# A change to a kernel

A Trainium2 kernel in raw Bass. Each change is traced through the code before it is run; then its result is given, and at the end why.

## The inputs

From the reference program:

~~~python
kernel_name = 'mk_conv_seq_d2_conv_nchw64_r2_2a6a9c'
~~~

The reference program's inputs, by name, type and shape:

~~~text
x: float32 [8, 32, 128, 128]
L0_conv_conv_w: float32 [72, 32]
L0_conv_bn_gamma: float32 [72]
L0_conv_bn_beta: float32 [72]
L0_conv_bn_mean: float32 [72]
L0_conv_bn_var: float32 [72]
L0_conv_lamb_l: float32 [32]
L0_conv_lamb_h: float32 [32]
L0_conv_inside_all: float32 [32, 1, 1]
L1_conv_w1: float32 [32, 32, 20, 20]
~~~

## The kernel

This version passes the check below.

~~~python
from contextlib import ExitStack
import numpy as np
import concourse.bass as bass
from concourse import mybir
N, C, H = 8, 32, 128
MODES = 20
GROUPS, TAPS = 8, 9
J, Q, S = 4, 3, 2
SQ = S * Q
PLANE = SQ * MODES
HALFP = Q * MODES
HALF = 33
NW = 2 * HALF
NF = MODES + 1
TRIPLES = 12
BPAD = 32
REACH = 4
LOWER = 12
SLOTS = 12
EDGE = SLOTS - 1
LANES = MODES + 1
MAIN = EDGE * LANES
NTAB = MAIN + 9
FILTERS = GROUPS * TAPS
KROWS = FILTERS + 2
FREQ = ([2, 1, 0, 19, 18, 3, 4, 5, 15, 16, 17], [6, 7, 8, 12, 13, 14, 9, 10, 11, None, None])
FORWARD = ((2, -1), (5, 1), (0, 1), (6, 1))
MIRROR = ((2, 1), (10, -1), (5, -1), (8, -1))
DC_SLOT = 2
O_LT = 0
O_RU = O_LT + 2 * 64
O_BT = O_RU + 4 * 64
O_L = O_BT + N * N
O_EYE = O_L + 6 * 64
O_EX = O_EYE + 4 * C
O_TW = O_EX + J * PLANE
O_LH = O_TW + NW
O_TURN = O_LH + 3 * H
NC128 = O_TURN + S * Q * C
P_TAB = 0
P_OWN = 4 * NTAB
P_LH = P_OWN + 3 * C
P_BN = P_LH + 3 * C
NPAR = P_BN + 4
def frequency(s, j, q):
    a = min(Q * j + q, MODES // 2)
    return a if s == 0 else (MODES - a) % MODES
def column(s, b):
    return b if s == 0 else (MODES - b) % MODES
def channel_order():
    return np.array([2 * (g * 8 + t * 4 + i) + e for t in range(2) for g in range(2)
                     for e in range(2) for i in range(4)])
def gaussian():
    k = np.exp(-0.5 * np.arange(-REACH, REACH + 1, dtype=np.float32) ** 2)
    return (k / k.sum()).astype(np.float64)
def blur_matrix(n):
    k = gaussian()
    m = np.zeros((n, n))
    for o in range(n):
        for i in range(2 * REACH + 1):
            m[o, min(max(o + i - REACH, 0), n - 1)] += k[i]
    return m
def constants():
    th = 2 * np.pi / H
    h = np.arange(H)
    edge = np.zeros((2, H))
    edge[0, 1], edge[0, H - 1] = 1, -1
    edge[1, H - 2], edge[1, 0] = 1, -1
    taps = [(di, dj) for di in (-1, 0, 1) for dj in (-1, 0, 1)]
    lt = np.zeros((H, 2, 32))
    for half in range(2):
        for k, a in enumerate(FREQ[half]):
            if a is not None:
                lt[:, 0, half * SLOTS + k] = np.cos(th * a * h)
                lt[:, 1, half * SLOTS + k] = np.sin(th * a * h)
        lt[:, 0, half * SLOTS + EDGE] = edge[half]
    lt = np.tile(lt.reshape(H // 2, 2 * 64), (2, 1))
    ru = np.zeros((2, H, 2, 32))
    for lane in range(LANES):
        c, sn = np.cos(th * (lane % MODES) * h), np.sin(th * (lane % MODES) * h)
        ru[0, :, 0, lane], ru[1, :, 0, lane] = c, -sn
        ru[0, :, 1, lane], ru[1, :, 1, lane] = -sn, -c
    for e in range(2):
        ru[0, :, 0, LANES + e] = edge[e]
        ru[1, :, 1, LANES + e] = edge[e]
    ru = ru.reshape(2, 4, 32, 64).transpose(0, 2, 1, 3).reshape(64, 4 * 64)
    ru = np.tile(ru, (2, 1))
    ls = np.zeros((2, 2, 32, 6, 2, 32 * 2))
    for half in range(2):
        for ri in range(2):
            unit = 1 if ri == 0 else 1j
            for dj in (-1, 0, 1):
                for b in range(MODES):
                    eb = np.exp(1j * th * b)
                    terms = [(b, unit * eb ** dj)]
                    if ri == 0 and dj:
                        terms.append((LANES, 1) if dj < 0 else (LANES + 1, eb))
                    for lane, z in terms:
                        w = z * np.conj(eb)
                        f = (np.real(z), w.imag, -w.real) if half == 0 else (w.imag, np.real(z), -np.imag(z))
                        for k in range(3):
                            ls[half, ri, lane, dj + 1, 0, k * MODES + b] = f[k]
            unit = 1 if ri == 0 else -1j
            for di in (-1, 0, 1):
                for e in range(2):
                    for k0, a in enumerate(FREQ[half]):
                        if a is None:
                            continue
                        ea = np.exp(1j * th * a)
                        z = unit * ea ** di
                        w = z * np.conj(ea)
                        f = (np.real(z), w.imag, -w.real) if e == 0 else (w.imag, np.real(z), -np.imag(z))
                        for k in range(3):
                            ls[half, ri, e * EDGE + k0, 3 + di + 1, 1, k * MODES + a] = f[k]
    lsum = np.stack([ls[..., i, 0 if i < 3 else 1, :] for i in range(6)], -2).reshape(128, 6 * 64)
    eye = np.zeros((2, 2, C, 2, 2, C))
    for half in range(2):
        for sign in range(2):
            eye[half, :, :, half, sign, :] = np.eye(C) * (1 - 2 * sign)
    eye = eye.reshape(128, 4 * C)
    phi = lambda a: np.array([1, np.cos(th * a), np.sin(th * a)])
    ex = np.zeros((128, J, 2, Q, MODES))
    for j in range(J):
        half, (at, step) = j // 2, FORWARD[j]
        for q in range(Q):
            a0 = FREQ[half][at + step * q]
            for b0 in range(MODES):
                for (a, b), sign in (((a0, b0), (1, 1)), (((MODES - a0) % MODES, (MODES - b0) % MODES), (-1, 1))):
                    for k in range(3):
                        for pl in range(2):
                            ex[k * MODES + b, j, pl, q, b0] += sign[pl] * phi(a)[k]
                            ex[64 + k * MODES + a, j, pl, q, b0] += sign[pl] * phi(b)[k]
    ex = ex.reshape(128, J * PLANE)
    tab = np.zeros((KROWS, 2, 2, NTAB))
    for half in range(2):
        for k0, a in enumerate(FREQ[half]):
            if a is None:
                continue
            for lane in range(LANES):
                b = lane % MODES
                ea, eb = np.exp(1j * th * a), np.exp(1j * th * b)
                g = 1 - 1j * np.conj(ea) * np.conj(eb)
                at = k0 * LANES + lane
                for t, (di, dj) in enumerate(taps):
                    z = g * ea ** di * eb ** dj
                    tab[t:FILTERS:TAPS, half, 0, at] = z.real
                    tab[t:FILTERS:TAPS, half, 1, at] = -z.imag
                tab[FILTERS, half, 0, at], tab[FILTERS, half, 1, at] = g.real, -g.imag
                if a == 0 and b == 0:
                    tab[FILTERS + 1, half, 0, at] = 1
        for t, (di, dj) in enumerate(taps):
            if di == (-1, 1)[half]:
                tab[t:FILTERS:TAPS, half, :, MAIN + dj + 1] = 1
            if dj:
                tab[t:FILTERS:TAPS, half, :, MAIN + 3 + (0 if dj < 0 else 3) + di + 1] = 1
    kept = np.concatenate([np.arange(HALF), np.arange(H - HALF, H)])
    tw = np.zeros((2, 2, BPAD, H))
    for b in range(MODES):
        tw[0, 0, b], tw[0, 1, b] = np.cos(th * h * b), -np.sin(th * h * (b + 1))
        tw[1, 0, b], tw[1, 1, b] = -np.sin(th * h * b), -np.cos(th * h * (b + 1))
    rows = blur_matrix(H)
    tw = (tw.reshape(128, H) @ rows.T)[:, kept] * (0.5 / (H * H))
    tw[:, HALF] = 0
    lh = np.zeros((3, 128, H))
    for s in range(3):
        for a in range(MODES + 1):
            lh[s, s * NF + a] = rows @ np.cos(th * h * a)
            lh[s, 64 + s * NF + a] = rows @ np.sin(th * h * a)
    wide = np.zeros((128, NC128), np.float32)
    order = np.arange(C).reshape(C // 2, 2).T.reshape(-1)
    wide[:, O_LT:O_RU] = lt
    wide[:, O_RU:O_BT] = ru
    wide[:, O_BT:O_L] = blur_matrix(N).T.reshape(1, -1)
    wide[:, O_L:O_EYE] = lsum
    wide[:, O_EYE:O_EX] = eye
    wide[:, O_EX:O_TW] = ex
    wide[:, O_TW:O_LH] = tw
    wide[:, O_LH:O_TURN] = lh.reshape(3, 128, H // 2, 2).transpose(1, 0, 3, 2).reshape(128, -1)
    for s in range(S):
        for q in range(Q):
            at = O_TURN + (s * Q + (q if s == 0 else Q - 1 - q)) * C
            wide[q * C:(q + 1) * C, at:at + C] = blur_matrix(C).T[:, order]
    narrow = np.zeros((KROWS, P_LH), np.float32)
    narrow[:, P_TAB:P_OWN] = tab.reshape(KROWS, -1)
    group = channel_order() // (C // GROUPS)
    narrow[:FILTERS, P_OWN:P_OWN + C] = (np.arange(FILTERS) // TAPS)[:, None] == group[None]
    narrow[FILTERS, P_OWN + C:P_OWN + 2 * C] = 1
    narrow[FILTERS + 1, P_OWN + 2 * C:P_LH] = -1
    return wide, narrow
def hartley_conv_kernel(nc, x, wide, narrow, conv_wt, mix_w, out):
    fp32 = mybir.dt.float32
    ALU = mybir.AluOpType
    ACT = mybir.ActivationFunctionType
    HC = C // 2
    RING = 3
    def view(ap, *dims):
        return bass.AP(tensor=ap.tensor, offset=ap.offset, ap=[ap.ap[0], *[list(d) for d in dims]])
    def from_(n, least):
        return not isinstance(n, int) or n >= least
    ctx = ExitStack()
    with ctx:
        def sb(name, shape):
            return ctx.enter_context(nc.sbuf_tensor(name, shape, fp32))
        def sem(name):
            return ctx.enter_context(nc.semaphore(name))
        x_ring = sb("x_ring", [128, RING, HC, 2, H])
        k_wide = sb("k_wide", [128, NC128])
        k_tab = sb("k_tab", [KROWS, NPAR])
        conv_sb = sb("conv_sb", [C, FILTERS])
        w_sb = sb("w_sb", [128, S * Q * MODES, C])
        y_sb = sb("y_sb", [128, 2, 8, 4, 32])
        spec = sb("spec", [128, 2, SLOTS, 32])
        prod = sb("prod", [128, 2, EDGE, LANES])
        edges = sb("edges", [128, 6, 32])
        edges_t = sb("edges_t", [128, 6, C])
        basis = sb("basis", [128, C])
        bn = sb("bn", [KROWS, 6])
        gain = sb("gain", [KROWS, 3, C])
        gmask = sb("gmask", [KROWS, C])
        lf = sb("lf", [96, 1])
        kb = sb("kb", [KROWS, C])
        parts = sb("parts", [128, 2, 2, HALFP])
        spread = sb("spread", [128, N, PLANE])
        acc = sb("acc", [128, N, PLANE])
        idle = sb("idle", [128, 256])
        mixin = sb("mixin", [128, HALFP, J, 3, N])
        mixed = sb("mixed", [Q * C, N, S * J, BPAD])
        modes = sb("modes", [128, 2, (C + 2) * NF + 1])
        cols = sb("cols", [128, 2, TRIPLES, NW])
        rows = sb("rows", [128, 2, C // 2, 2, H])
        ps = ctx.enter_context(nc.psum_tensor("ps", [128, 8, 512], fp32))
        tables_in, turn_in, filter_in, sums_in, rest_in = map(
            sem, ("tables_in", "turn_in", "filter_in", "sums_in", "rest_in"))
        weights_in = [sem(f"weights_in{i}") for i in range(2)]
        x_in = [sem(f"x_in{i}") for i in range(2 * RING)]
        idle_ready, cleared = sem("idle_ready"), sem("cleared")
        s1_done, y_out, s2_done, spec_out = map(sem, ("s1_done", "y_out", "s2_done", "spec_out"))
        setup, root_done, logit_done, lf_done, kb_done, coef_done = map(
            sem, ("setup", "root_done", "logit_done", "lf_done", "kb_done", "coef_done"))
        edge_done, edges_out, prod_done, basis_done, basis_out, sums_done, parts_done = map(
            sem, ("edge_done", "edges_out", "prod_done", "basis_done", "basis_out", "sums_done", "parts_done"))
        spread_done, acc_done, last_share = map(sem, ("spread_done", "acc_done", "last_share"))
        zeroed, mixin_dve, mixin_act, mix_done, mixed_act, mixed_dve = map(
            sem, ("zeroed", "mixin_dve", "mixin_act", "mix_done", "mixed_act", "mixed_dve"))
        gaps_zero, turned, modes_act, modes_dve, t_done, cols_act, cols_dve = map(
            sem, ("gaps_zero", "turned", "modes_act", "modes_dve", "t_done", "cols_act", "cols_dve"))
        f_done, rows_act, rows_dve = map(sem, ("f_done", "rows_act", "rows_dve"))
        out_done = [sem(f"out_done{i}") for i in range(2)]
        B_Z, B_COEF, B_SMALL = 4, 6, 7
        AT_LOGIT, AT_BASIS, AT_SUM = 0, 16, 64
        B_T, B_F = 3, (5, 6, 7)
        B_TURN, B_MIX = 1, 5
        def const(offset, *dims):
            return view(k_wide[:, offset:offset + 1], *dims)
        block = ctx.enter_context(nc.Block())
        CHUNKS = [(s, r, 6 if s == 0 else 5) for s in range(3) for r in range(2)]
        PLACED = (1, 1, 2, 2, 3, 3)
        ROUND = 3
        @block.sync
        def _(sp):
            by_pair = x.rearrange("n (i e) (k r) w -> n (e k) i (r w)", e=2, r=2)
            def load(n, g):
                u = n % RING
                if n >= RING:
                    sp.wait_ge(s1_done, 2 * (n - RING) + g + 1)
                sp.dma_start(x_ring[:, u, 8 * g:8 * g + 8, :, :].rearrange("p i r w -> p i (r w)"),
                             by_pair[n, :, 8 * g:8 * g + 8, :]).then_inc(x_in[2 * u + g], 16)
            load(0, 0)
            sp.dma_start(k_wide[:, O_RU:O_BT], wide[:, O_RU:O_BT]).then_inc(turn_in, 16)
            load(0, 1)
            load(1, 0)
            sp.dma_start(k_tab[:, :], narrow).then_inc(filter_in, 16)
            sp.dma_start(conv_sb[:, :], conv_wt).then_inc(filter_in, 16)
            load(1, 1)
            sp.dma_start(k_wide[:, O_BT:O_TW], wide[:, O_BT:O_TW]).then_inc(sums_in, 16)
            load(2, 0)
            load(2, 1)
            part = S * Q * MODES // 2
            for n in range(3, N):
                for g in range(2):
                    load(n, g)
                if n < 5:
                    cut = slice((n - 3) * part, (n - 2) * part)
                    sp.dma_start(w_sb[:, cut, :], mix_w[:, cut, :]).then_inc(weights_in[n - 3], 16)
                if n == 5:
                    sp.dma_start(k_wide[:, O_TW:], wide[:, O_TW:]).then_inc(rest_in, 16)
            to_pair = out.rearrange("n (k g) h w -> n k (g h w)", g=2).rearrange("n k (q e) -> n q k e", e=2 * H)
            def store(n, u):
                for s in range(3):
                    sp.wait_ge(rows_act, n * ROUND + PLACED[2 * s])
                    sp.wait_ge(rows_dve, n * ROUND + PLACED[2 * s])
                    pairs = to_pair[bass.ds(n, 1), :, s:HC:3, :].rearrange("a q k e -> q (a k) e")
                    sp.dma_start(pairs, rows[:, u, s:HC:3, :, :].rearrange("q k r w -> q k (r w)")
                                 ).then_inc(out_done[u], 16)
            for n in range(2):
                store(n, n)
            with sp.Fori(1, N // 2) as it:
                for u in range(2):
                    store(it * 2 + u, u)
            for u in range(2):
                sp.wait_ge(out_done[u], 48 * (N // 2))
        @block.tensor
        def _(pe):
            def keep_busy(count):
                for _ in range(count):
                    nc.tensor.matmul(ps[:, 0, 0:256], idle[:, 0:128], idle[:, :], start=True, stop=True)
            def stage1(n, g):
                u = n % RING
                pe.wait_ge(x_in[2 * u + g], 16 * (n // RING + 1))
                if n > 0:
                    pe.wait_ge(y_out, 2 * (n - 1) + g + 1)
                for r in range(2):
                    for e in range(2):
                        rows_in = slice(64 * e, 64 * e + 64)
                        for t in range(2):
                            last = nc.tensor.matmul(ps[64 * t:64 * t + 64, 2 * g + e, :],
                                                    k_wide[rows_in, O_LT + 64 * r:O_LT + 64 * r + 64],
                                                    x_ring[rows_in, u, 8 * g + 4 * t:8 * g + 4 * t + 4, r, :],
                                                    start=(r == 0), stop=(r == 1))
                last.then_inc(s1_done, 1)
            def stage2(n, g):
                if n == 0 and g == 0:
                    pe.wait_ge(turn_in, 16)
                pe.wait_ge(y_out, 2 * n + g + 1)
                if n > 0 and g == 0:
                    pe.wait_ge(spec_out, n)
                for block_w in range(4):
                    for t in range(2):
                        rows_in = slice(64 * t, 64 * t + 64)
                        for half in range(2):
                            last = nc.tensor.matmul(
                                view(ps[64 * half:64 * half + 64, B_Z + t, 8 * g:8 * g + 1], (1, 8), (16, SLOTS)),
                                k_wide[rows_in, O_RU + 64 * block_w:O_RU + 64 * block_w + 64],
                                y_sb[rows_in, g, :, block_w, half * SLOTS:(half + 1) * SLOTS],
                                start=(block_w == 0), stop=(block_w == 3))
                last.then_inc(s2_done, 1)
            def logits(n):
                if n == 0:
                    pe.wait_ge(filter_in, 32)
                pe.wait_ge(spec_out, n + 1)
                if n > 0:
                    pe.wait_ge(parts_done, n)
                nc.tensor.matmul(ps[0:FILTERS, B_SMALL, AT_LOGIT:AT_LOGIT + 1], conv_sb[:, :],
                                 spec[0:C, n % 2, DC_SLOT, 0:1], start=True, stop=True).then_inc(logit_done, 1)
            def coefficients(n):
                pe.wait_ge(kb_done, n + 1)
                if n > 0:
                    pe.wait_ge(prod_done, n)
                for quad in range(4):
                    last = nc.tensor.matmul(ps[32 * quad:32 * quad + 32, B_COEF, 0:NTAB], kb[:, :],
                                            k_tab[:, P_TAB + quad * NTAB:P_TAB + (quad + 1) * NTAB],
                                            start=True, stop=True)
                last.then_inc(coef_done, 1)
            def edge_sums(n):
                if n == 0:
                    pe.wait_ge(sums_in, 16)
                pe.wait_ge(edges_out, n + 1)
                for k in range(3):
                    for side in range(2):
                        i = 3 * side + k
                        last = nc.tensor.matmul(ps[64 * side:64 * side + 64, B_SMALL, AT_BASIS:AT_BASIS + C],
                                                const(O_L + 64 * i, (1, 64)), edges_t[:, i, :],
                                                start=(k == 0), stop=(k == 2))
                last.then_inc(basis_done, 1)
            def mode_sums(n):
                pe.wait_ge(prod_done, n + 1)
                pe.wait_ge(basis_out, n + 1)
                u = n % 2
                def out_at(j, lo, hi):
                    return ps[32 * j:32 * j + 32, B_SMALL, AT_SUM + lo:AT_SUM + hi]
                def plus_minus(half, sign):
                    return const(O_EYE + (half * 2 + sign) * C, (1, C))
                for j in range(J):
                    at, step = FORWARD[j]
                    nc.tensor.matmul(out_at(j, 0, PLANE), plus_minus(j // 2, 0),
                                     view(prod[:, u, at, 0:1], (0, 2), (step * LANES, Q), (1, MODES)),
                                     start=True, stop=False)
                for pl in range(2):
                    for j in range(J):
                        at, step = MIRROR[j]
                        nc.tensor.matmul(out_at(j, pl * HALFP, (pl + 1) * HALFP), plus_minus(j // 2, 1 - pl),
                                         view(prod[:, u, at, MODES:MODES + 1], (step * LANES, Q), (-1, MODES)),
                                         start=False, stop=False)
                for j in range(J):
                    last = nc.tensor.matmul(out_at(j, 0, PLANE), basis[:, :], const(O_EX + j * PLANE, (1, PLANE)),
                                            start=False, stop=True)
                last.then_inc(sums_done, 1)
            pe.wait_ge(idle_ready, 1)
            keep_busy(6)
            pe.wait_ge(tables_in, 16)
            for n in range(N):
                stage1(n, 0)
                if n > 1:
                    edge_sums(n - 2)
                if n > 0:
                    stage2(n - 1, 1)
                if n > 1:
                    mode_sums(n - 2)
                stage1(n, 1)
                if n > 0:
                    logits(n - 1)
                stage2(n, 0)
                if n > 0:
                    coefficients(n - 1)
            stage2(N - 1, 1)
            edge_sums(N - 2)
            mode_sums(N - 2)
            logits(N - 1)
            keep_busy(2)
            coefficients(N - 1)
            keep_busy(3)
            edge_sums(N - 1)
            mode_sums(N - 1)
            pe.wait_ge(rest_in, 16)
            keep_busy(8)
            for half in weights_in:
                pe.wait_ge(half, 16)
            pe.wait_ge(mixin_dve, 1)
            pe.wait_ge(mixin_act, 1)
            for b in range(MODES):
                for q in range(Q):
                    at = (b % 8) * 2 * J * N
                    for s in range(S):
                        last = nc.tensor.matmul(
                            view(ps[q * C:(q + 1) * C, B_MIX + b // 8, at:at + 1], (1, 2 * J * N)),
                            w_sb[:, (s * Q + q) * MODES + b, :],
                            mixin[:, q * MODES + b, :, 1 - s:3 - s, :], start=(s == 0), stop=(s == 1))
                if b % 8 == 7 or b == MODES - 1:
                    last.then_inc(mix_done, 1)
            def turn(n):
                if from_(n, 1):
                    pe.wait_ge(modes_act, n)
                    pe.wait_ge(modes_dve, n)
                for s in range(S):
                    for j in range(J):
                        here = [q for q in range(Q) if (Q * j + q <= MODES // 2 if s == 0
                                                        else 0 < Q * j + q < MODES // 2)]
                        a = Q * j + here[0] if s == 0 else MODES - (Q * j + here[-1])
                        first = here[0] if s == 0 else Q - 1 - here[-1]
                        size = len(here) * C
                        for quad in range(4):
                            to = a + quad % 2
                            bank, slot = (0, to) if to < LOWER else (1, to - LOWER)
                            last = nc.tensor.matmul(
                                ps[32 * quad:32 * quad + 32, B_TURN + bank, slot * C:slot * C + size],
                                mixed[:, n, s * J + j, :],
                                k_wide[0:Q * C, O_TURN + (s * Q + first) * C:O_TURN + (s * Q + first) * C + size],
                                start=True, stop=True)
                last.then_inc(turned, 1)
            def await_modes(n):
                pe.wait_ge(modes_act, n + 1)
                pe.wait_ge(modes_dve, n + 1)
                if from_(n, 1):
                    pe.wait_ge(cols_act, n)
                    pe.wait_ge(cols_dve, n)
            def to_columns(n, u):
                for t in range(TRIPLES):
                    first = t // 6 * HC + t % 6 * 3
                    for half in (slice(0, 64), slice(64, 128)):
                        last = nc.tensor.matmul(ps[half, B_T + t // 6, (t % 6) * NW:(t % 6 + 1) * NW],
                                                modes[half, u, first * NF:first * NF + 64],
                                                k_wide[half, O_TW:O_TW + NW], start=True, stop=True)
                    if t in (5, TRIPLES - 1):
                        last.then_inc(t_done, 1)
            def to_rows(n, u, part, next_columns=False):
                if part == 0:
                    pe.wait_ge(cols_act, n + 1)
                    pe.wait_ge(cols_dve, n + 1)
                for k in range(3 * part, 3 * part + 3):
                    s, r, nt = CHUNKS[k]
                    if k >= 3:
                        pe.wait_ge(rows_dve if k % 2 == 0 else rows_act, n * ROUND + PLACED[k - 3])
                    elif from_(n, 1):
                        pe.wait_ge(rows_dve if k % 2 == 0 else rows_act, (n - 1) * ROUND + PLACED[k + 3])
                    if k == 2 and next_columns:
                        await_modes(n + 1)
                    for g in range(2):
                        last = nc.tensor.matmul(ps[64 * g:64 * g + 64, B_F[k % 3], 0:nt * NW],
                                                const(O_LH + s * H + r * H // 2, (1, H // 2)),
                                                cols[:, u, 6 * g:6 * g + nt, :], start=True, stop=True)
                    last.then_inc(f_done, 1)
            keep_busy(2)
            pe.wait_ge(gaps_zero, 1)
            pe.wait_ge(mixed_dve, 1)
            pe.wait_ge(mixed_act, 1)
            turn(0)
            keep_busy(2)
            await_modes(0)
            to_columns(0, 0)
            turn(1)
            for n in range(N):
                to_rows(n, n % 2, 0, next_columns=n + 1 < N)
                if n + 1 < N:
                    to_columns(n + 1, (n + 1) % 2)
                if n + 2 < N:
                    turn(n + 2)
                to_rows(n, n % 2, 1)
        def place_modes(copy, bank, u):
            lo, size = (0, LOWER) if bank == 0 else (LOWER, NF - LOWER)
            return copy(view(modes[:, u, lo:lo + 1], (NF, C), (1, size)),
                        view(ps[:, B_TURN + bank, 0:1], (1, C), (C, size)))
        def place_rows(copy, k, u):
            s, r, nt = CHUNKS[k]
            return copy(view(rows[:, u, s, r, 0:1], (3 * 2 * H, nt), (H - HALF, 2), (1, HALF)),
                        view(ps[:, B_F[k % 3], 0:1], (NW, nt), (HALF, 2), (1, HALF)))
        def unmix(copy, bank):
            b0, nb = bank * 8, min(8, MODES - bank * 8)
            copy(view(mixed[:, 0, 0, b0:b0 + 1], (BPAD, J), (S * J * BPAD, N), (1, nb)),
                 view(ps[0:Q * C, B_MIX + bank, 0:1], (2 * N, J), (1, N), (2 * J * N, nb)))
            skip = 0
            if bank == 0:
                skip = 1
                copy(view(mixed[:, 0, J, 0:1], (BPAD, J), (S * J * BPAD, N)),
                     view(ps[0:Q * C, B_MIX, N:N + 1], (2 * N, J), (1, N)))
            first, at = MODES - b0 - skip, N + skip * 2 * J * N
            return copy(view(mixed[:, 0, J, first:first + 1], (BPAD, J), (S * J * BPAD, N), (-1, nb - skip)),
                        view(ps[0:Q * C, B_MIX + bank, at:at + 1], (2 * N, J), (1, N), (2 * J * N, nb - skip)))
        def place_parts(copy, j):
            part = slice(C * j, C * j + C)
            return copy(view(mixin[part, 0, j, 0, 0:1], (N, 2), (J * 3 * N, Q * MODES), (1, N)),
                        view(acc[part, 0, 0:1], (Q * MODES, 2), (1, Q * MODES), (PLANE, N)))
        def place_minus_odd(j):
            part = slice(C * j, C * j + C)
            return nc.scalar.mul(view(mixin[part, 0, j, 2, 0:1], (J * 3 * N, Q * MODES), (1, N)),
                                 view(acc[part, 0, 0:1], (1, Q * MODES), (PLANE, N)), -1.0)
        @block.scalar
        def _(act):
            act.dma_start(k_wide[:, O_LT:O_RU], wide[:, O_LT:O_RU]).then_inc(tables_in, 16)
            def filters(n):
                act.wait_ge(logit_done, n + 1)
                nc.scalar.activation(lf[0:FILTERS, :], ps[0:FILTERS, B_SMALL, AT_LOGIT:AT_LOGIT + 1], ACT.Tanh,
                                     bias=bn[0:FILTERS, 5:6], scale=bn[0:FILTERS, 4:5]).then_inc(lf_done, 1)
                act.wait_ge(lf_done, n + 1)
                if n > 0:
                    act.wait_ge(coef_done, n)
                nc.scalar.mul(kb[:, :], gmask[:, :], lf[0:KROWS, :]).then_inc(kb_done, 1)
            def keep_basis(n):
                act.wait_ge(basis_done, n + 1)
                if n > 0:
                    act.wait_ge(sums_done, n)
                nc.scalar.copy(basis[:, :], ps[:, B_SMALL, AT_BASIS:AT_BASIS + C]).then_inc(basis_out, 1)
            def keep_parts(n):
                act.wait_ge(sums_done, n + 1)
                if n > 1:
                    act.wait_ge(acc_done, n - 1)
                nc.scalar.copy(view(parts[:, n % 2, 0, 0:1], (1, PLANE)),
                               ps[:, B_SMALL, AT_SUM:AT_SUM + PLANE]).then_inc(parts_done, 1)
            act.wait_ge(setup, 1)
            nc.scalar.activation(bn[:, 1:2], bn[:, 0:1], ACT.Sqrt).then_inc(root_done, 1)
            act.wait_ge(setup, 4)
            for n in range(N):
                if n > 0:
                    keep_basis(n - 1)
                    keep_parts(n - 1)
                filters(n)
            keep_basis(N - 1)
            keep_parts(N - 1)
            act.wait_ge(last_share, 1)
            act.wait_ge(zeroed, 2)
            for j in range(J):
                last = place_minus_odd(j)
            last.then_inc(mixin_act, 1)
            act.wait_ge(mix_done, 1)
            unmix(nc.scalar.copy, 0)
            act.wait_ge(mix_done, 3)
            unmix(nc.scalar.copy, 2).then_inc(mixed_act, 1)
            def modes_step(n, u):
                act.wait_ge(turned, n + 1)
                if from_(n, 2):
                    act.wait_ge(t_done, n * 2 - 2)
                place_modes(nc.scalar.copy, 0, u).then_inc(modes_act, 1)
            def cols_step(n, u):
                act.wait_ge(t_done, n * 2 + 1)
                nc.scalar.copy(cols[:, u, 0:6, :], ps[:, B_T, 0:6 * NW]).then_inc(cols_act, 1)
            def rows_step(n, u, it, chunks):
                if from_(it, 1) and chunks[0] < 3:
                    act.wait_ge(out_done[u], it * 48)
                for k in chunks:
                    act.wait_ge(f_done, n * 6 + k + 1)
                    place_rows(nc.scalar.copy, k, u).then_inc(
                        rows_act, 1)
            def write_step(n, u, it):
                rows_step(n, u, it, (0, 2))
                cols_step(n + 1, 1 - u)
                modes_step(n + 2, u)
                rows_step(n, u, it, (4,))
            modes_step(0, 0)
            cols_step(0, 0)
            modes_step(1, 1)
            for n in (0, 1):
                write_step(n, n, 0)
            with act.Fori(1, N // 2 - 1) as it:
                for u in range(2):
                    write_step(it * 2 + u, u, it)
            rows_step(N - 2, 0, N // 2 - 1, (0, 2))
            cols_step(N - 1, 1)
            rows_step(N - 2, 0, N // 2 - 1, (4,))
            rows_step(N - 1, 1, N // 2 - 1, (0, 2, 4))
        @block.vector
        def _(dve):
            tt = nc.vector.tensor_tensor
            nc.vector.memset(idle[:, :], 0.5).then_inc(idle_ready, 1)
            nc.vector.memset(lf[:, :], 1.0)
            nc.vector.memset(edges[:, :, :], 0.0).then_inc(cleared, 1)
            def turn_rows(n, g):
                dve.wait_ge(s1_done, 2 * n + g + 1)
                if n > 0:
                    dve.wait_ge(s2_done, 2 * (n - 1) + g + 1)
                nc.vector.transpose(view(y_sb[:, g, 0, 0, 0:1], (1, 1024)),
                                    view(ps[:, 2 * g, 0:1], (1, 1024))).then_inc(y_out, 1)
            def turn_columns(n):
                dve.wait_ge(s2_done, 2 * n + 2)
                if n > 1:
                    dve.wait_ge(prod_done, n - 1)
                nc.vector.transpose(view(spec[:, n % 2, 0, 0:1], (1, SLOTS * 32)),
                                    view(ps[:, B_Z, 0:1], (16, SLOTS), (512, 2), (1, 16))).then_inc(spec_out, 1)
            def products(n):
                u = n % 2
                dve.wait_ge(coef_done, n + 1)
                dve.wait_ge(spec_out, n + 1)
                if n > 0:
                    dve.wait_ge(edges_out, n)
                else:
                    dve.wait_ge(cleared, 1)
                tt(edges[:, 0:3, 0:LANES + 2], view(spec[:, u, EDGE, 0:1], (0, 3), (1, LANES + 2)),
                   view(ps[:, B_COEF, MAIN:MAIN + 1], (1, 3), (0, LANES + 2)), ALU.mult)
                tt(view(edges[:, 3, 0:1], (32, 3), (EDGE, 2), (1, EDGE)),
                   view(spec[:, u, 0, LANES:LANES + 1], (0, 3), (1, 2), (32, EDGE)),
                   view(ps[:, B_COEF, MAIN + 3:MAIN + 4], (1, 3), (3, 2), (0, EDGE)), ALU.mult).then_inc(edge_done, 1)
                dve.wait_ge(edge_done, n + 1)
                if n > 0:
                    dve.wait_ge(basis_done, n)
                nc.vector.transpose(view(edges_t[:, 0, 0:1], (1, 6 * 32)),
                                    view(edges[:, 0, 0:1], (1, 6 * 32))).then_inc(edges_out, 1)
                if n > 1:
                    dve.wait_ge(sums_done, n - 1)
                tt(prod[:, u, :, :], spec[:, u, 0:EDGE, 0:LANES],
                   view(ps[:, B_COEF, 0:1], (LANES, EDGE), (1, LANES)), ALU.mult).then_inc(prod_done, 1)
            turn_rows(0, 0)
            turn_rows(0, 1)
            dve.wait_ge(filter_in, 32)
            def bn_at(i):
                return k_tab[:, P_BN + i:P_BN + i + 1]
            def row_of(i):
                return k_tab[:, P_LH + i * C:P_LH + (i + 1) * C]
            def own(i):
                return k_tab[:, P_OWN + i * C:P_OWN + (i + 1) * C]
            nc.vector.tensor_scalar(bn[:, 0:1], bn_at(3), 1e-5, None, ALU.add).then_inc(setup, 1)
            nc.vector.scalar_tensor_tensor(gain[:, 0, :], row_of(2), 1.0, row_of(0), op0=ALU.add, op1=ALU.mult)
            tt(gain[:, 1, :], row_of(2), row_of(0), ALU.mult)
            nc.vector.scalar_tensor_tensor(gain[:, 2, :], row_of(1), 1.0, own(1), op0=ALU.add,
                                           op1=ALU.mult).then_inc(setup, 1)
            dve.wait_ge(setup, 2)
            tt(gain[:, 0, :], gain[:, 0, :], own(0), ALU.mult)
            tt(gain[:, 1, :], gain[:, 1, :], own(2), ALU.mult)
            dve.wait_ge(root_done, 1)
            nc.vector.reciprocal(bn[:, 2:3], bn[:, 1:2]).then_inc(setup, 1)
            dve.wait_ge(setup, 3)
            tt(bn[:, 3:4], bn[:, 2:3], bn_at(0), ALU.mult)
            tt(gmask[:, :], gain[:, 0, :], gain[:, 1, :], ALU.add).then_inc(cleared, 1)
            dve.wait_ge(cleared, 2)
            tt(gmask[:, :], gmask[:, :], gain[:, 2, :], ALU.add)
            nc.vector.tensor_scalar(bn[:, 4:5], bn[:, 3:4], 1.0 / (H * H), None, ALU.mult)
            tt(bn[:, 0:1], bn[:, 3:4], bn_at(2), ALU.mult).then_inc(cleared, 1)
            dve.wait_ge(cleared, 3)
            tt(bn[:, 5:6], bn_at(1), bn[:, 0:1], ALU.subtract).then_inc(setup, 1)
            for n in range(1, N):
                turn_rows(n, 0)
                turn_columns(n - 1)
                turn_rows(n, 1)
                products(n - 1)
            turn_columns(N - 1)
            products(N - 1)
            dve.wait_ge(acc_done, N - 1)
            dve.wait_ge(parts_done, N)
            share = blur_matrix(N)[:, N - 1]
            for k in np.flatnonzero(share):
                last = nc.vector.scalar_tensor_tensor(
                    acc[:, int(k), :], view(parts[:, 1, 0, 0:1], (1, PLANE)), float(share[k]), acc[:, int(k), :],
                    op0=ALU.mult, op1=ALU.add)
            last.then_inc(last_share, 1)
            dve.wait_ge(last_share, 1)
            dve.wait_ge(zeroed, 2)
            for j in range(J):
                last = place_parts(nc.vector.tensor_copy, j)
            last.then_inc(mixin_dve, 1)
            for quad in range(4):
                bank, slot = (1, NF - 1 - LOWER) if quad % 2 == 0 else (0, 0)
                last = nc.vector.memset(ps[32 * quad:32 * quad + 32, B_TURN + bank, slot * C:slot * C + C], 0.0)
            last.then_inc(gaps_zero, 1)
            dve.wait_ge(mix_done, 2)
            unmix(nc.vector.tensor_copy, 1).then_inc(mixed_dve, 1)
            def modes_step(n, u):
                dve.wait_ge(turned, n + 1)
                if from_(n, 2):
                    dve.wait_ge(t_done, n * 2 - 2)
                place_modes(nc.vector.tensor_copy, 1, u).then_inc(modes_dve, 1)
            def cols_step(n, u):
                dve.wait_ge(t_done, n * 2 + 2)
                nc.vector.tensor_copy(cols[:, u, 6:TRIPLES, :],
                                      ps[:, B_T + 1, 0:(TRIPLES - 6) * NW]).then_inc(cols_dve, 1)
            def rows_step(n, u, it, chunks):
                if from_(it, 1) and chunks[0] < 3:
                    dve.wait_ge(out_done[u], it * 48)
                for k in chunks:
                    dve.wait_ge(f_done, n * 6 + k + 1)
                    place_rows(nc.vector.tensor_copy, k, u).then_inc(
                        rows_dve, 1)
            def write_step(n, u, it):
                rows_step(n, u, it, (1,))
                cols_step(n + 1, 1 - u)
                modes_step(n + 2, u)
                rows_step(n, u, it, (3, 5))
            modes_step(0, 0)
            cols_step(0, 0)
            modes_step(1, 1)
            for n in (0, 1):
                write_step(n, n, 0)
            with dve.Fori(1, N // 2 - 1) as it:
                for u in range(2):
                    write_step(it * 2 + u, u, it)
            rows_step(N - 2, 0, N // 2 - 1, (1,))
            cols_step(N - 1, 1)
            rows_step(N - 2, 0, N // 2 - 1, (3, 5))
            rows_step(N - 1, 1, N // 2 - 1, (1, 3, 5))
        @block.gpsimd
        def _(pool):
            tt = nc.gpsimd.tensor_tensor
            nc.gpsimd.memset(mixin[:, :, :, :, :], 0.0)
            nc.gpsimd.memset(mixed[:, :, :, :], 0.0).then_inc(zeroed, 1)
            nc.gpsimd.memset(modes[:, :, :], 0.0)
            nc.gpsimd.memset(rows[:, :, :, :, :], 0.0).then_inc(zeroed, 1)
            pool.wait_ge(sums_in, 16)
            def spread_step(n):
                pool.wait_ge(parts_done, n + 1)
                lo = max(n - REACH, 0)
                src = view(parts[:, n % 2, 0, 0:1], (0, N - lo), (1, PLANE))
                weight = const(O_BT + n * N + lo, (1, N - lo), (0, PLANE))
                if n == 0:
                    tt(acc[:, :, :], src, weight, ALU.mult).then_inc(acc_done, 1)
                    return
                pool.wait_ge(acc_done, n)
                tt(spread[:, lo:, :], src, weight, ALU.mult).then_inc(spread_done, 1)
                pool.wait_ge(spread_done, n)
                tt(acc[:, lo:, :], acc[:, lo:, :], spread[:, lo:, :], ALU.add).then_inc(acc_done, 1)
            for n in range(N - 1):
                spread_step(n)
def kernel(**inputs):
    import concourse.bacc as bacc
    from concourse.bass_utils import run_bass_kernel_spmd
    wide, narrow = constants()
    order = channel_order()
    w1 = np.asarray(inputs["L1_conv_w1"])[order]
    a_at = np.array([[[frequency(s, j, q) for q in range(Q)] for s in range(S)] for j in range(J)])
    b_at = np.array([[column(s, b) for b in range(MODES)] for s in range(S)])
    mix_w = w1[:, :, a_at[:, :, :, None], b_at[None, :, None, :]]
    mix_w = mix_w.transpose(2, 0, 3, 4, 5, 1).reshape(J * C, S * Q * MODES, C)
    mix_w = np.ascontiguousarray(mix_w)
    def per_channel(a):
        return np.broadcast_to(np.asarray(a).reshape(C)[order], (KROWS, C))
    def per_filter(a):
        a = np.asarray(a).reshape(FILTERS, 1)
        return np.concatenate([a, a[:KROWS - FILTERS]], 0)
    narrow = np.concatenate(
        [narrow] + [per_channel(inputs[f"L0_conv_{k}"]) for k in ("lamb_l", "lamb_h", "inside_all")]
        + [per_filter(inputs[f"L0_conv_bn_{k}"]) for k in ("gamma", "beta", "mean", "var")], 1)
    arrays = {
        "x": np.ascontiguousarray(inputs["x"]),
        "wide": wide,
        "narrow": np.ascontiguousarray(narrow, dtype=np.float32),
        "conv_wt": np.ascontiguousarray(np.asarray(inputs["L0_conv_conv_w"]).T[order]),
        "mix_w": mix_w,
    }
    nc = bacc.Bacc("TRN2", target_bir_lowering=False, num_devices=1)
    args = [nc.dram_tensor(k, a.shape, mybir.dt.from_np(a.dtype), kind="ExternalInput").ap()
            for k, a in arrays.items()]
    out = nc.dram_tensor("out", (N, C, H, H), mybir.dt.float32, kind="ExternalOutput").ap()
    hartley_conv_kernel(nc, *args, out)
    result = run_bass_kernel_spmd(nc, [arrays], core_ids=[0])
    return result.results[0]["out"]
~~~

## The check

Each version is built for the chip and then run in the instruction-level simulator with its race detector on. The run must end, and the outputs must be finite and agree with the reference within bounds. A version can fail by a data race, a semaphore race, a deadlock, NaN or inf, wrong values, a read of memory that it has not written, or a refusal by the build. The simulator fills memory that was never written with NaN and refuses most reads of bytes that still belong to an earlier tile.

## Change 1, to the kernel above

~~~diff
--- before.py
+++ after.py
@@ -248,13 +248,12 @@
         out_done = [sem(f"out_done{i}") for i in range(2)]
         B_Z, B_COEF, B_SMALL = 4, 6, 7
         AT_LOGIT, AT_BASIS, AT_SUM = 0, 16, 64
-        B_T, B_F = 3, (5, 6, 7)
+        B_T, B_F = 3, ((0, 5), (6, 7))
         B_TURN, B_MIX = 1, 5
         def const(offset, *dims):
             return view(k_wide[:, offset:offset + 1], *dims)
         block = ctx.enter_context(nc.Block())
         CHUNKS = [(s, r, 6 if s == 0 else 5) for s in range(3) for r in range(2)]
-        PLACED = (1, 1, 2, 2, 3, 3)
         ROUND = 3
         @block.sync
         def _(sp):
@@ -287,8 +286,8 @@
             to_pair = out.rearrange("n (k g) h w -> n k (g h w)", g=2).rearrange("n k (q e) -> n q k e", e=2 * H)
             def store(n, u):
                 for s in range(3):
-                    sp.wait_ge(rows_act, n * ROUND + PLACED[2 * s])
-                    sp.wait_ge(rows_dve, n * ROUND + PLACED[2 * s])
+                    sp.wait_ge(rows_act, n * ROUND + s + 1)
+                    sp.wait_ge(rows_dve, n * ROUND + s + 1)
                     pairs = to_pair[bass.ds(n, 1), :, s:HC:3, :].rearrange("a q k e -> q (a k) e")
                     sp.dma_start(pairs, rows[:, u, s:HC:3, :, :].rearrange("q k r w -> q k (r w)")
                                  ).then_inc(out_done[u], 16)
@@ -462,23 +461,26 @@
                                                 k_wide[half, O_TW:O_TW + NW], start=True, stop=True)
                     if t in (5, TRIPLES - 1):
                         last.then_inc(t_done, 1)
-            def to_rows(n, u, part, next_columns=False):
-                if part == 0:
+            def to_rows(n, u, s):
+                pair = n * ROUND + s
+                if s == 0:
                     pe.wait_ge(cols_act, n + 1)
                     pe.wait_ge(cols_dve, n + 1)
-                for k in range(3 * part, 3 * part + 3):
-                    s, r, nt = CHUNKS[k]
-                    if k >= 3:
-                        pe.wait_ge(rows_dve if k % 2 == 0 else rows_act, n * ROUND + PLACED[k - 3])
-                    elif from_(n, 1):
-                        pe.wait_ge(rows_dve if k % 2 == 0 else rows_act, (n - 1) * ROUND + PLACED[k + 3])
-                    if k == 2 and next_columns:
-                        await_modes(n + 1)
+                if pair >= 2:
+                    pe.wait_ge(rows_act, pair - 1)
+                    pe.wait_ge(rows_dve, pair - 1)
+                nt = CHUNKS[2 * s][2]
+                banks = B_F[(u + s) % 2]
+                for step in range(2):
                     for g in range(2):
-                        last = nc.tensor.matmul(ps[64 * g:64 * g + 64, B_F[k % 3], 0:nt * NW],
-                                                const(O_LH + s * H + r * H // 2, (1, H // 2)),
-                                                cols[:, u, 6 * g:6 * g + nt, :], start=True, stop=True)
-                    last.then_inc(f_done, 1)
+                        for r in range(2):
+                            at = 64 * (step ^ r)
+                            last = nc.tensor.matmul(ps[64 * g:64 * g + 64, banks[r], 0:nt * NW],
+                                                    k_wide[at:at + 64, O_LH + s * H + r * 64:O_LH + s * H + r * 64 + 64],
+                                                    cols[at:at + 64, u, 6 * g:6 * g + nt, :],
+                                                    start=(step == 0), stop=(step == 1))
+                            if step == 1 and g == 1:
+                                last.then_inc(f_done, 1)
             keep_busy(2)
             pe.wait_ge(gaps_zero, 1)
             pe.wait_ge(mixed_dve, 1)
@@ -489,12 +491,15 @@
             to_columns(0, 0)
             turn(1)
             for n in range(N):
-                to_rows(n, n % 2, 0, next_columns=n + 1 < N)
+                to_rows(n, n % 2, 0)
+                if n + 1 < N:
+                    await_modes(n + 1)
+                to_rows(n, n % 2, 1)
                 if n + 1 < N:
                     to_columns(n + 1, (n + 1) % 2)
                 if n + 2 < N:
                     turn(n + 2)
-                to_rows(n, n % 2, 1)
+                to_rows(n, n % 2, 2)
         def place_modes(copy, bank, u):
             lo, size = (0, LOWER) if bank == 0 else (LOWER, NF - LOWER)
             return copy(view(modes[:, u, lo:lo + 1], (NF, C), (1, size)),
@@ -502,7 +507,7 @@
         def place_rows(copy, k, u):
             s, r, nt = CHUNKS[k]
             return copy(view(rows[:, u, s, r, 0:1], (3 * 2 * H, nt), (H - HALF, 2), (1, HALF)),
-                        view(ps[:, B_F[k % 3], 0:1], (NW, nt), (HALF, 2), (1, HALF)))
+                        view(ps[:, B_F[(u + s) % 2][r], 0:1], (NW, nt), (HALF, 2), (1, HALF)))
         def unmix(copy, bank):
             b0, nb = bank * 8, min(8, MODES - bank * 8)
             copy(view(mixed[:, 0, 0, b0:b0 + 1], (BPAD, J), (S * J * BPAD, N), (1, nb)),
~~~

### Trace

1. The diff, hunk by hunk.
 - `B_F` changes from banks `(5, 6, 7)` to two bank pairs, `((0, 5), (6, 7))`. `PLACED` is deleted.
 - `store` waits for `n * ROUND + s + 1` on `rows_act` and `rows_dve`.
 - `to_rows(n, u, s)` now handles one triple offset s with both r. It waits once per pair on both rows semaphores. Each K=128 matmul becomes two K=64 matmuls (partitions 0:64 and 64:128 of `k_wide` and `cols`) that accumulate in PSUM. `f_done` rises at step 1, g 1, once per r.
 - The image loop calls `to_rows` three times, with `await_modes(n + 1)` between s=0 and s=1, and `to_columns`/`turn` before s=2.
 - `place_rows` reads `B_F[(u + s) % 2][r]`.

2. Store counts. Old `PLACED[2 * s]` gave 1, 2, 3 for s = 0, 1, 2, and new `s + 1` gives the same. ACT places chunks 0, 2, 4 and DVE places 1, 3, 5, so each semaphore gains exactly one per s. After image n, pair s, each stands at 3n+s+1. Nothing else uses `PLACED` after the diff. Closed.

3. Do writer and readers select the same bank? PE uses `B_F[(u + s) % 2]` with u = n%2, and pair = 3n+s has parity n+s. For n=0 the pairs use (0,5), (6,7), (0,5); for n=1 they use (6,7), (0,5), (6,7). The sequence alternates across the image boundary. `place_rows` receives a Python u even inside `Fori`, where n = 2*it+u, so its index is static and equal to the PE's. ACT takes r=0 (bank 0 or 6), and DVE takes r=1 (bank 5 or 7).

4. Reuse of a bank pair. Pair p overwrites what pair p-2 used, and `pe.wait_ge(rows_act, pair - 1)` with the same DVE wait requires p-1 placements, that is pairs 0 through p-2. For p=2 the threshold is 1; for n=3, s=1 (p=10) it is 9, covering pairs 0..8; for the last, p=23, it is 22. PE cannot write a bank still being read. `n` is a Python integer in the PE's tail loop, so `pair >= 2` is no register comparison.

5. `f_done`. At step 1, g 1, the order is r=0 then r=1, giving 6n+2s+1 then 6n+2s+2, equal to the readers' `n * 6 + k + 1` with k=2s+r. When r=0 is signalled, step 1 for g=0, r=0 and g=1, r=0 have both been issued earlier or are that instruction itself. The Trainium skill's tensor-engine page states that matmuls complete in program order, so all 128 output partitions are ready. ACT may then read bank 0 while PE writes bank 5 for g=1, r=1; these are different banks.

6. Does bank 0 have another live user? `keep_busy` writes `ps[:, 0, 0:256]`, but its last call is before `await_modes(0)`, before any `to_rows`. Stage 1 used banks 0..3, whose last reads by DVE are covered by stage 2's `y_out` wait of 16 on the PE. `turn` uses banks 1 and 2, and `to_columns` uses 3 and 4. Bank 0 is free.

7. Banks 5, 6, 7 held the mixing output. ACT drains banks 5 and 7, and DVE drains 6. The PE waits for `mixed_dve` and `mixed_act` before `turn(0)`, thus before the first row matmul. The ACT increment sits on its final unmix copy. Closed.

8. Possible deadlock: DVE places chunk 3 only after `cols_step(n+1)` and `modes_step(n+2)`. Can PE wait for chunk 3 too early? Image n=0: pairs 0 and 1 need no placement; `await_modes(1)` needs `modes_*` 2 (`modes_step(1, 1)`, after `turn(1)`) and `cols_*` 1. PE then issues `to_columns(1)` (t_done 4) and `turn(2)` (turned 3). Pair 2 needs one placement by each engine, chunks 0 and 1, which both precede their column steps. The chain moves.

9. Middle trip n=3. Pair 9 needs count 8, which is pair 7, image 2 s=1; DVE reaches that after `modes_step(4)`, whose `turn(4)` was issued before `to_rows(2, 0, 2)`. Pair 10 needs 9, the last of image 2, already computed. `await_modes(4)` needs modes 5 and cols 4, both satisfied by earlier steps. Pair 11 needs 10, chunks 0 and 1 of image 3. Those wait for `out_done[1]` 48, from `store(1)`, which depends only on image 1. The last image skips `to_columns` and `turn`; its final pair needs 22, the first placement of image 7. No cycle.

10. `cols` reuse. `cols_step(n+1, 1-u)` overwrites what `to_rows(n-1)` read. Its `t_done` threshold comes from `to_columns(n+1)`, issued after `to_rows(n-1, ..., 2)` and completing after it. `B_T` is rewritten only after `await_modes(n+1)` saw `cols_*` n+1. The two `modes` buffers are also unchanged in order: `modes_step(n+2)` waits for t_done 2n+2, image n's columns.

11. Arithmetic. The old operand `const(O_LH + s * H + r * H // 2, (1, H // 2))` covers the same 64 columns as the new slice, over all 128 partitions. The split computes the cosine half and sine half, and step `64 * (step ^ r)` visits both halves for each r: r=0 gets 0 then 64, and r=1 gets 64 then 0. The sum is the old contraction apart from rounding order. Output width is at most 6*66 = 396 fp32, inside a bank; start partitions are 0 and 64, legal. `k_wide` is loaded under `rest_in`, and `cols` is fully written by ACT and DVE.

12. Accumulation bits. At step 0, g=0 touches quadrants 0-1 and g=1 quadrants 2-3 of each bank. The PSUM page limits the clear to bank × written quadrants, so g=1's start does not clear g=0's group. No other start falls in the same region before step 1. Both halves therefore add.

13. Row tiles are the sharp question. `to_columns` already writes one bank from two row tiles, but into different quadrants. Here row tile 0 and row tile 64 write the same bank × quadrants: for bank 0 and g=0, instruction 0 (rows 0:64) and instruction 4 (rows 64:128). The Trainium skill's PSUM page says two such writes at once collide. Can they overlap? Instruction 1 (g=0, r=1) uses array tile (64,0) and completes after instruction 0. Instruction 4 needs that same array tile (64,0), so it follows instruction 1's streaming, which trails instruction 0. Likewise instruction 5 uses tile (0,0) after instruction 0, but its bank-5 partner is instruction 1, started just after instruction 0. Instruction 4 lies between in issue order, and it waits for tile (64,0), hence for instruction 1, before instruction 5 issues. Instructions 6 and 7 repeat this for g=1. By timing the writes are serial. No semaphore separates them, so a checker demanding explicit order across row tiles would object; the printed code does not settle that.

14. Weighing: counts, banks, reuse, data and progress all close. The riskiest access is step 1's accumulation into a bank × quadrant by the other row tile; it closes on `at = 64 * (step ^ r)` together with in-order matmuls. The forecast is a pass, with a PSUM bank conflict as the main alternative.

Verdict before the run: it passes the check (chance of passing: 68 in 100).

### Result

The version failed with a data race.

~~~text
PsumBankConflict: PSUM bank conflict (core 0): PE WRITE(ps) and the earlier PE WRITE(ps) both use PSUM bank 0, partitions 0-31, and nothing orders them: the earlier instruction is PE instruction #832 and engine PE is only synchronized with PE instructions through #799. PSUM collision: two Tensor Engine matmuls from different row tiles (stationary operands at SBUF partitions 0 and 64, tiling mode 64x64) write the same PSUM bank quadrant (partitions 0-63 and 0-63) without ordering. The PE array runs different row tiles of one tiling mode concurrently; on trn2 this is NRT error 1004 (PSUM_COLLISION) at 4 or more fp32 columns per matmul and silently wrong sums at 1-2 columns.
Prior Instruction I-1133 :  PE Matmult wait:S[cols_dve]>=1 out=[dt.float32@ps_set:[[4096, 64], [1, 396]]] in=[dt.float32@cols_set:[[1584, 64], [1, 396]], dt.float32@k_wide_set+1506:[[2082, 64], [1, 64]]] start_tensor_calc=True stop_tensor_calc=False tile_size=(64, 64) tile_position=(0, 0) 
Current Instruction I-1137 :  PE Matmult out=[dt.float32@ps_set:[[4096, 64], [1, 396]]] in=[dt.float32@cols_set+101376:[[1584, 64], [1, 396]], dt.float32@k_wide_set+134754:[[2082, 64], [1, 64]]] start_tensor_calc=False stop_tensor_calc=True tile_size=(64, 64) tile_position=(64, 0) 
~~~

## Trying a fix

Step 13 names this pair: I-1133 (tile_position (0, 0)) and I-1137 ((64, 0)) are instructions 0 and 4, both on bank 0, partitions 0-63. Issue order does not count. Every step 1 matmul here needs a wait or an explicit drain covering its step 0 partner; reordering `at` cannot supply it.

~~~diff
--- before.py
+++ after.py
@@ -245,5 +245,5 @@
         gaps_zero, turned, modes_act, modes_dve, t_done, cols_act, cols_dve = map(
             sem, ("gaps_zero", "turned", "modes_act", "modes_dve", "t_done", "cols_act", "cols_dve"))
-        f_done, rows_act, rows_dve = map(sem, ("f_done", "rows_act", "rows_dve"))
+        f_done, half_done, rows_act, rows_dve = map(sem, ("f_done", "half_done", "rows_act", "rows_dve"))
         out_done = [sem(f"out_done{i}") for i in range(2)]
         B_Z, B_COEF, B_SMALL = 4, 6, 7
@@ -482,4 +482,7 @@
                             if step == 1 and g == 1:
                                 last.then_inc(f_done, 1)
+                    if step == 0:
+                        last.then_inc(half_done, 1)
+                        pe.wait_ge(half_done, pair + 1)
             keep_busy(2)
             pe.wait_ge(gaps_zero, 1)
~~~

The increment sits on step 0's fourth matmul, and matmuls complete in program order, so the wait covers all four before step 1 starts. `half_done` rises once per pair, matching `pair + 1`, from 1 to 24, and nothing else increments it. Across pairs the `rows_act` and `rows_dve` waits already order bank reuse. The remaining risk is a checker that does not let one row tile's increment cover the other, or a later fault that the stop hid. Chance of passing: 88 in 100.

The patched version passed the check.

The run confirms that a wait on `half_done` between the steps is enough for this check; the patched version was not run on a chip. It cures the fault: no step 1 matmul can meet its step 0 partner in flight. The split and the bank pairs stay, but any overlap of the two steps within a pair is given up. Each matmul needs only its own partner, so one wait for all four is slightly coarser than necessary.

## Why change 1 failed

The deciding rule comes from the Trainium skill's PSUM page: writes from different row tiles of one tiling mode may not meet in one PSUM bank quadrant, and software has to synchronize them. Before the change, one K=128 matmul with `start=True, stop=True` produced each output, so no second row tile wrote it.

The hazard is real on trn2: at 4 or more columns it raises error 1004. Whether this interleaving, with a matmul on the same tile between the pair, would overlap on a chip is not run, and neither the code nor a page settles it.

The trace in hindsight. Step 13 found the exact pair, then closed it without support with "By timing the writes are serial". It assumed that sharing array tile (64,0) with instruction 1 orders instruction 4 after instruction 0. Instruction 0 sits on row tile 0, and no semaphore wait in the failing version covers it before instruction 4. In-order start and completion still permits overlap across row tiles.

The passing code showed the pattern to compare: `stage1` gives each row half its own bank with `2 * g + e`, `stage2` uses `B_Z + t`, and `to_columns` sends each half to its own quadrants. Step 13 compared only the last. Step 14 then ranked this conflict below a pass, resting on "in-order matmuls". The deciding steps 3, 4 and 5, on bank choice, reuse and counts, hold.

To carry over. When a change lets matmuls from different row tiles of one tiling mode write one PSUM bank quadrant, as a contraction split over SBUF partition halves does here, require a semaphore order, directly or through another engine, or an explicit drain between the writes. Matmul order and estimated timing do not supply one.
